# A change to a kernel

A Trainium2 kernel in raw Bass. Each change is traced through the code before it is run; then its result is given, and at the end why.

## The inputs

From the reference program:

~~~python
kernel_name = 'mk_xattn_ffn_d1_seqx_r2_444e0b'
~~~

The reference program's inputs, by name, type and shape:

~~~text
x: float32 [4, 2048, 512]
ctx_512: float32 [4, 77, 256]
L0_xattn_Wq: float32 [512, 512]
L0_xattn_bq: float32 [512]
L0_xattn_Wk: float32 [256, 512]
L0_xattn_bk: float32 [512]
L0_xattn_Wv: float32 [256, 512]
L0_xattn_bv: float32 [512]
L0_xattn_Wo: float32 [512, 512]
L0_xattn_bo: float32 [512]
L0_ffn_gate_w: float32 [8, 512]
L0_ffn_expert_w: float32 [8, 512, 512]
~~~

## The kernel

This version passes the check below. Parts that the changes do not touch are left out, as marked.

~~~python
import math
from contextlib import ExitStack
import concourse.bass as bass
from concourse import mybir
F32, F32R, F16, BF16, I32 = (mybir.dt.float32, mybir.dt.float32r, mybir.dt.float16,
                             mybir.dt.bfloat16, mybir.dt.int32)
ALU = mybir.AluOpType
ACT = mybir.ActivationFunctionType
X = mybir.AxisListType.X
P = 128
B, LQ, DM = 4, 2048, 512
LK, DC = 77, 256
H = 16
DK = DM // H
E = 8
EPS = 1e-5
KT = DM // P
CT = DC // P
HG = P // DK
TPC = 4
CH = TPC * P
NCHUNK = B * LQ // CH
CPB = NCHUNK // B
P_DVE = 2
KR = 3 * DK + 1
VR = 96
VC = DK + 1
NTOK = B * LQ
REGION = NTOK + P
ROW = DM + 3
C_RSTD, C_NMR, C_ID = DM, DM + 1, DM + 2
NTILE = NTOK // P + E
UNROLL = 8
SCALE = 1.0 / float(DK) ** 0.5
TOP = 16384.0
def order(text):
    names = [(w.rstrip("0123456789"), w) for w in text.split()]
    return [(kind, *(int(d) for d in w[len(kind):])) for kind, w in names]
STEPS = order("""
    T0 T1 NM C0 T2 C1 T3 O0 C2 S00 S01 Q0 S02 S03 O1 S10 M00 C3 S11 M01 Q1 S12 PV0 S13 M02 GC M03 M10 S20 S21 M11 M12
    O2 M13 S22 S23 Q2 R S30 S31 PV1 M20 Q3 S32 M21 S33 M22 PV2 M23 O3 M30 GX PV3 M31 M32 M33
""")
VECTOR = order("""
    T0 T1 NM C0 T2 C1 K T3 O0 B0 P00 P01 C2 Q0 O1 M00 B1 L0 C3 M01 L1 P10 P11 L2 Q1 M02 GC M03 L3 M10 M11 H P20 LE P21
    M12 V0 O2 M13 B2 Q2 R V1 M20 SL P30 Q3 M21 M22 M23 V2 P31 O3 M30 B3 GX VE M31 M32 M33 V3
""")
SCALAR = order("""
    T0 T1 C0 T2 C1 T3 S00 S01 C2 Q0 S02 S03 C3 S10 S11 Q1 S12 S13 S20 S21 S22 S23 Q2 X0 S30 S31 Q3 S32 X1 X2 S33 X3
""")
GPSIMD = order("""
    A0 A1 A2 P02 P03 A3 P12 P13 F P22 P23 P32 P33 G D
""")
STEPS_LAST = order("""
    NM C0 C1 C2 C3 O0 S00 S01 O1 S02 S03 O2 S10 S11 GC O3 S12 S13 E00 E01 S20 S21 R PV0 E02 E03 S22 S23 E10 E11
    PV1 S30 S31 E12 E13 S32 S33 E20 E21 PV2 E22 E23 PV3
""")
VECTOR_LAST = order("""
    NM C0 C1 C2 C3 O0 B0 P00 P01 O1 B1 O2 B2 P10 GC H O3 B3 VE P11 E00 E01 P20 R SL V0 E02 E03 P21 E10 E11 V1 P30 E12
    E13 P31 E20 E21 V2 E22 E23 V3
""")
SCALAR_LAST = order("""
    C0 C1 C2 C3 S00 S01 S02 S03 S10 S11 S12 S13 E00 E01 S20 S21 E02 E03 S22 S23 E10 E11 S30 S31 E12 E13 S32 S33
    E20 E21 E22 E23
""")
STEPS_END = order("""
    C0 C1 C2 C3 E30 O0 E31 GC E32 O1 R E33 O2 E40 E41 O3 E42 E43 E50 E51 E52 E53 E60 E61 E62 E63 E70 E71 E72 E73
""")
VECTOR_END = order("""
    C0 C1 C2 C3 E30 O0 B0 E31 GC H E32 O1 B1 R PD SL E33 TA O2 B2 E40 E41 O3 B3 VE TB E42 E43 E50 E51 E52 E53
    E60 E61 E62 E63 E70 E71 E72 E73
""")
SCALAR_END = order("""
    C0 C1 C2 C3 E30 E31 E32 E33 E40 E41 E42 E43 E50 E51 E52 E53 E60 E61 E62 E63 E70 E71 E72 E73
""")
FRONT, CORE, TAIL = {"T", "Q", "M", "GX"}, {"NM", "S", "PV", "P", "V", "K", "A"}, {"C", "O", "GC", "R", "B", "H", "VE", "SL", "G", "D"}
NEXT = {"X", "L", "LE", "F"}
BANKED = {"T", "C", "NM", "Q", "M", "O", "GX", "GC", "R", "E"}
SPLIT = {"T", "C", "Q", "E"}
WB, SB = 4, 2
def steps_of(front, core, tail, new=False, table=STEPS):
    return [s for s in table if (s[0] in FRONT and front) or (s[0] in CORE and core) or (s[0] in TAIL and tail)
            or (s[0] in NEXT and new)]
assert VECTOR.index(("GC",)) < VECTOR.index(("GX",))
assert STEPS[-1] == ("M", KT - 1, TPC - 1)
for _pe, _dve, _act in ((STEPS, VECTOR, SCALAR), (STEPS_LAST, VECTOR_LAST, SCALAR_LAST), (STEPS_END, VECTOR_END, SCALAR_END)):
    for _kinds, _table in ((BANKED, _dve), (SPLIT, _act)):
        assert [s for s in _pe if s[0] in _kinds] == [s for s in _table if s[0] in _kinds]
ENDINGS = {id(STEPS): (STEPS_LAST, STEPS_END), id(VECTOR): (VECTOR_LAST, VECTOR_END),
           id(SCALAR): (SCALAR_LAST, SCALAR_END)}
class Chunk:
    def __init__(self, b, c):
        self.b, self.c = b, c
    def plus(self, k):
        return Chunk(self.b, self.c + k)
    @property
    def static(self):
        return isinstance(self.b, int)
    @property
    def n(self):
        return self.b * CPB + self.c
    @property
    def slot(self):
        return self.c % CPB
    @property
    def batch(self):
        return self.b + self.c // CPB
    def is_(self, k):
        return self.static and self.n == k
    def steps(self, table=STEPS):
        i = self.n if self.static else 1
        if i >= NCHUNK - 1 and id(table) in ENDINGS:
            return ENDINGS[id(table)][i - NCHUNK + 1]
        return steps_of(i < NCHUNK - 1, 0 <= i < NCHUNK, i >= 1, i < NCHUNK - 2, table)
    def number(self, what, kinds):
# ... lines 115 to 117 left out
        k = own.index(what)
        if self.is_(-1):
            return k
        if self.is_(0):
            return first + k
        if self.is_(NCHUNK):
            before = len([s for s in STEPS_LAST if s[0] in kinds])
            return first + second + full * (NCHUNK - 2) + before + k
        return (self.n - 1) * full + (first + second + k)
def build(nc, x, ctx, Wq, bq, Wk, bk, Wv, bv, Wo, bo, gate_w, expert_w, out):
    es = ExitStack()
    sems = {}
    def sb(name, shape, dt=F32, stack=es):
        return stack.enter_context(nc.sbuf_tensor(name, shape, dt))
    def sem(name):
        if name not in sems:
            sems[name] = es.enter_context(nc.semaphore(name))
        return sems[name]
    def wait_alone(eng, name, value):
        eng.wait_ge(sem(name), value)
        eng.sem_inc(sem("waited_alone"))
    def steps(eng, name):
        n = [0]
        def do(ins):
            n[0] += 1
            ins.then_inc(sem(name), 1)
            eng.wait_ge(sem(name), n[0])
        return do
    rows = nc.dram_tensor("rows_by_expert", [E * REGION + 2 * P, ROW], F32)
    rows = rows.ap()
    k_st = nc.dram_tensor("key_stacks", [3 * DK, H, B + 1, LK], F32).ap()
# ... lines 149 to 153 left out
    S_WQ, S_WO, S_G, S_V, S_WG, S_E = range(6)
# ... lines 155 to 163 left out
    slot = sb("slot", [P, 2, TPC], I32)
    attention = ExitStack()
    def sa(name, shape, dt=F32):
        return sb(name, shape, dt, attention)
# ... lines 168 to 177 left out
    bo_rep = sa("bo_rep", [P, DM])
# ... lines 179 to 203 left out
    SLOT = 2 * KT * DM * 2
    def at(name, shape, dt, where, more=0):
        return nc.alloc_sbuf_tensor_at(name, shape, dt, offset=low + place[where] + more)
    def slot_at(name, shape, dt, k, more=0):
        return at(name, shape, dt, "experts", k * SLOT + more)
    xt = [slot_at(f"xt_{c}", [P, TPC, DM], F32, k) for c, k in ((0, 1), (1, 2), (2, 0))]
# ... lines 210 to 217 left out
    def row_factors(m, pool, do):
        par = m.slot % 2
        wait_alone(pool, "ln2_stats", m.n + 1)
        do(nc.gpsimd.tensor_tensor(pay[:, par, :, C_RSTD], ve2[:], pows[:, 0, :], ALU.pow))
        do(nc.gpsimd.tensor_tensor(mv2[:, :, 1], mv2[:, :, 0], pay[:, par, :, C_RSTD], ALU.mult))
        nc.gpsimd.tensor_scalar(pay[:, par, :, C_NMR], mv2[:, :, 1], -1.0, None, ALU.mult)\
            .then_inc(sem("pay_stats"), 1)
    def scatter(m, pool):
        par = m.slot % 2
        wait_alone(pool, "slot_ready", m.n + 1)
        wait_alone(pool, "pay_stats", m.n + 2)
        for t in range(TPC):
            nc.gpsimd.indirect_dma_start(
                out=rows, out_offset=bass.IndirectOffsetOnAxis(ap=slot[:, par, t:t + 1], axis=0),
                in_=pay[:, par, t, :], in_offset=None).then_inc(sem(f"scattered{par}"), 16)
    def load_keys(sp, b):
        sp.dma_start(k_next[0:3 * DK, :, :].bitcast(F32), k_st[:, :, bass.ds(b, 1), :].rearrange("p h a s -> p h (a s)"))\
            .then_inc(sem("keys_in"), 16)
    def build_k(b):
        nc.vector.wait_ge(sem("keys_in"), 16 * (b + 1))
        for j in range(HG):
            src = k_next[0:DK, j:H:HG, :].bitcast(F32)
            ins = nc.vector.tensor_copy(k_cur[j * DK:(j + 1) * DK, :, j * LK:(j + 1) * LK], src)
        ins.then_inc(sem("k_built"), 1)
    def stack_k(tt, b):
        wait_alone(tt, "k_built", b + 1)
        tt.tensor_copy(k_now[0:3 * DK, :, :], k_next[0:3 * DK, :, :].bitcast(F32)).then_inc(sem("stack_built"), 1)
    def copy_v(b):
        for dst, src in zip(v_now, v_all):
            ins = nc.vector.tensor_copy(dst[:], src[:, bass.ds(b, 1), :, :].rearrange("p a h k -> p (a h) k"))
        ins.then_inc(sem("v_built"), 1)
    with ExitStack() as st:
        def sp_(name, shape, dt=F32):
            return sb(name, shape, dt, st)
# ... lines 252 to 257 left out
        BQ, BK, BO, BV = range(4)
# ... lines 259 to 269 left out
        M_CX, M_WV = 6, 7
        onesf = sp_("onesf", [P, P])
        NB = 8
        bank = [st.enter_context(nc.psum_tensor(f"prep{i}", [P, 512], F32)) for i in range(NB)]
# ... lines 274 to 280 left out
        def ready(eng, *u):
            if u in by_dve:
                eng.wait_ge(sem("prep_dve"), by_dve.index(u) + 1)
            else:
                eng.wait_ge(sem("prep_act"), by_act.index(u) + 1)
        @blk.sync
        def _(sp):
            def load(dst, src, name):
                sp.dma_start(dst, src).then_inc(sem(name), 16)
            def by_feature(v):
                return v.rearrange("(t p) -> p t", p=P)
# ... lines 292 to 329 left out
            def reduce_max():
                c0, c1 = reductions.pop(0)
                pool.wait_ge(sem("mx_in"), 3 - len(reductions))
                nc.gpsimd.partition_all_reduce(mx[:, c0:c1], mx[:, c0:c1], P, bass.bass_isa.ReduceOp.max)\
                    .then_inc(sem("mx_out"), 1)
# ... lines 335 to 361 left out
            def sum_of(dst, pairs):
                for n, (a, b_) in enumerate(pairs):
                    ins = nc.tensor.matmul(dst, a, b_, start=n == 0, stop=n == len(pairs) - 1)
                return ins
# ... lines 366 to 415 left out
        def _(act):
# ... lines 417 to 419 left out
            def scaled(dst, src, col):
                act.wait_ge(sem(f"scale{col}"), 1)
                return nc.scalar.activation(dst, src, ACT.Identity, scale=scl[:, col:col + 1])
            def filled(*u):
                act.wait_ge(sem("prep_filled"), uses.index(u) + 1)
                return bank[uses.index(u) % NB]
# ... lines 426 to 459 left out
            for t in range(TPC):
                nc.scalar.activation(xn[:, t, :], xt[0][:, t, :], ACT.Identity, scale=rstd[:, t:t + 1],
                                     bias=nmr[:, t:t + 1]).then_inc(sem("xn_ready"), 1)
        @blk.vector
        def _(dve):
            do = steps(dve, "dve_prep")
            XY = mybir.AxisListType.XY
            def scales(c):
                col = slice(c, c + 1)
                do(nc.vector.tensor_scalar(mx[:, col], mx[:, col], 1e-25, None, ALU.max))
                do(nc.vector.tensor_scalar(inv[:, col].bitcast(I32), mx[:, col].bitcast(I32), 0x7F800000, None,
                                           ALU.bitwise_and))
                do(nc.vector.tensor_scalar(inv[:, col], inv[:, col], 1.0 / TOP, None, ALU.mult))
                do(nc.vector.reciprocal(scl[:, col], inv[:, col]))
                dve.sem_inc(sem(f"scale{c}"))
            def bound(c, a, b, terms):
                do(nc.vector.tensor_tensor(mx[:, c:c + 1], mx[:, a:a + 1], mx[:, b:b + 1], ALU.mult))
                do(nc.vector.tensor_scalar(mx[:, c:c + 1], mx[:, c:c + 1], float(terms), None, ALU.mult))
            def absmax(col, src, rows=P):
                return nc.vector.tensor_reduce(mx[0:rows, col:col + 1], src, XY, ALU.max,
                                               apply_absolute_value=True)
            def lo(dst, src, scale, hi):
                return nc.vector.scalar_tensor_tensor(out=dst, in0=src, scalar=scale, in1=hi, op0=ALU.mult,
                                                      op1=ALU.subtract)
# ... lines 484 to 491 left out
            def after_cx():
                dve.wait_ge(sem("ld_cx"), 16)
                absmax(M_CX, cx[:], LK)
                dve.wait_ge(sem("ld_wv"), 16)
                absmax(M_WV, craw["v"][:]).then_inc(sem("mx_in"), 1)
            def before_k():
                absmax(S_G, gT[:])
            def before_v():
                dve.wait_ge(sem("mx_out"), 1)
                bound(S_V, M_CX, M_WV, DC)
                scales(S_V)
                dve.wait_ge(sem("ld_wo"), 16)
                absmax(S_WO, wraw["o"][:]).then_inc(sem("mx_in"), 1)
            def wq_max():
                dve.wait_ge(sem("ld_wq"), 16)
                absmax(S_WQ, wraw["q"][:]).then_inc(sem("mx_in"), 1)
                dve.wait_ge(sem("mx_out"), 2)
                scales(S_WO)
                scales(S_G)
                bound(S_WG, S_WO, S_G, DM)
                scales(S_WG)
                dve.wait_ge(sem("mx_out"), 3)
                scales(S_WQ)
            def wo_lo():
                dve.wait_ge(sem("wo_hi"), 1)
                lo(wo[1][:], wraw["o"][:], scl[:, S_WO:S_WO + 1], wo[0][:])
            def wq_lo():
                dve.wait_ge(sem("wq_hi"), 1)
                lo(wq[1][:], wraw["q"][:], scl[:, S_WQ:S_WQ + 1], wq[0][:])
            def gate_split():
                do(nc.vector.tensor_scalar(gt[:, :, 0, :], gT[:], scl[:, S_G:S_G + 1], None, ALU.mult))
                lo(gt[:, :, 1, :], gT[:], scl[:, S_G:S_G + 1], gt[:, :, 0, :])
                nc.vector.tensor_scalar(bq_s[:], bvec[:, BQ, :], scl[:, S_WQ:S_WQ + 1], None, ALU.mult)
                nc.vector.tensor_scalar(exp_scale[:], inv[:, S_WQ:S_WQ + 1], SCALE, None, ALU.mult)
                nc.vector.tensor_tensor(inv_y[:], inv[:, S_WO:S_WO + 1], inv[:, S_V:S_V + 1], ALU.mult)
                nc.vector.tensor_tensor(inv_gc[:], inv[:, S_WG:S_WG + 1], inv[:, S_V:S_V + 1], ALU.mult)
            def chunk_0():
                dve.wait_ge(sem("x_in0"), 16)
                for t in range(TPC):
                    last = nc.vector.bn_stats(bst[:, t, :], xt[0][:, t, :])
                do(last)
                for t in range(TPC):
                    last = nc.vector.bn_aggr(mv[:, t, :], bst[:, t, :])
                do(last)
                nc.vector.tensor_scalar(ve[:], mv[:, :, 1], EPS, None, ALU.add).then_inc(sem("ln_stats"), 1)
            jobs = {("cx", 0): after_cx, ("g",): before_k, ("k", KT - 1): before_v, vs[0]: wq_max, vs[1]: gate_split,
                    ("wgT",): chunk_0, ("bo",): wo_lo, vs[3]: wq_lo}
# ... lines 539 to 580 left out
    def load_rows(sp, t, u):
        first = sp.value_load(tab[0:1, 0, bass.ds(t, 1)], min_val=0, max_val=E * REGION)
        sp.dma_start(row[:, u, :], rows[bass.ds(first, P), :]).then_inc(sem(f"row_in{u}"), 16)
    with ExitStack() as st:
# ... lines 585 to 591 left out
        def late(name, shape, dt=F32):
            size = 4 * math.prod(shape[1:])
            used_up[0] += -(-size // 32) * 32
            assert used_up[0] <= 16384 - 576
            return at(name, shape, dt, "q_st", used_up[0] - -(-size // 32) * 32)
# ... lines 597 to 605 left out
        which = late("which", [P, NTILE])
# ... lines 607 to 610 left out
        sbank = [st.enter_context(nc.psum_tensor(f"scoresT{c}", [P, 512], F32)) for c in range(SB)]
        obank = st.enter_context(nc.psum_tensor("pv", [P, TPC, 256], F32))
        wbank = [st.enter_context(nc.psum_tensor(f"work{c}", [P, 512], F32)) for c in range(WB)]
# ... lines 614 to 616 left out
        def use(i, *what):
            return i.number(what, BANKED)
        def bank_of(i, *what):
            j = i if i.static else Chunk(0, 1)
            return wbank[j.number(what, BANKED) % WB]
        def iterations(eng, iteration):
            iteration(Chunk(0, -1))
            iteration(Chunk(0, 0))
            with eng.Fori(0, B - 1) as b:
                for c in range(CPB):
                    iteration(Chunk(b, c + 1))
            for c in range(CPB):
                iteration(Chunk(B - 1, c + 1))
        def has_ln(i):
            return not i.static or i.n + 2 < NCHUNK
        class OwnCount:
            def __init__(self, per):
                self.per, self.before, self.done = per, 0, 0
            def begin(self, i):
                if not i.static:
                    if i.c == 1:
                        self.before += self.done
                    else:
                        assert self.done == self.per, self.done
                    self.base = (i.n - 1) * self.per + self.before
                else:
                    self.before += self.done + (self.per * (CPB * (B - 1) - 1) if i.n == NCHUNK - 3 else 0)
                    self.base = self.before
                self.done = 0
            def value(self):
                return self.base + self.done
        def p_lo(tt, eng, i, g, j):
            wait_alone(eng, "exp_done", H * i.n + g * HG + j + 1 + SB)
            return tt.tensor_tensor(pp[1][0:LK, g % 2, j, :], pf[:, j, :], pp[0][0:LK, g % 2, j, :], ALU.subtract)
        @blk.sync
        def _(sp):
            def pass_expert(e):
                sp.wait_ge(sem("e_summed"), e - 1)
                sp.dma_start(pay[:, e % 2, :, 0:DM], expert_w[e].rearrange("(t p) h -> p t h", p=P))\
                    .then_inc(sem(f"e_pre{e % 2}"), 16)
            def iteration(i):
                if not i.is_(-1) and not i.is_(NCHUNK):
                    sp.wait_ge(sem("work_used"), use(i, "NM") + 1)
                    sp.dma_start(q_st[3 * DK:KR, :, :].bitcast(F32), nmT[:].bitcast(F32))\
                        .then_inc(sem("max_stacked"), 16)
                if i.is_(0):
                    pass_expert(KT)
                    pass_expert(KT + 1)
                if not i.static or 1 <= i.n <= NCHUNK - 3:
                    n = i.plus(2)
                    wait_alone(sp, "work_used", use(i.plus(-1), "O", TPC - 1) + 1)
                    sp.dma_start(xt[n.slot][:],
                                 xv[bass.ds(n.n, 1), :, :, :].rearrange("a p t d -> p (a t) d"))\
                        .then_inc(sem(f"x_in{n.slot}"), 16)
                if i.slot == 0 and 0 <= (i.n if i.static else 1) < NCHUNK:
                    wait_alone(sp, "stack_built", i.batch + 1)
                    load_keys(sp, i.batch + 1)
                for kind, *at in i.steps():
                    if kind == "Q":
                        g, = at
                        if g % 2 and not i.is_(-1):
                            wait_alone(sp, "scores_ready", H * i.n + (g + 1) * HG)
                        if g % 2 or i.static:
                            sp.wait_ge(sem("work_used"), use(i, "Q", g) + 1)
                        for part, half in ((0, 0), (1, 1), (2, 0)) if g % 2 else ():
                            for j in range(HG):
                                sp.dma_start(
                                    q_st[part * DK:(part + 1) * DK, (g - 1) * HG + j:(g + 1) * HG:HG, :].bitcast(F32),
                                    q[half][j * DK:(j + 1) * DK, g - 1:g + 1, :].bitcast(F32))\
                                    .then_inc(sem(f"q_stacked{g // 2}"), 16)
                        if g < 2 and (i.is_(-1) or i.is_(0)):
                            pass_expert((i.n + 1) * KT + g + 2)
                if i.is_(NCHUNK - 1):
                    sp.wait_ge(sem("work_used"), use(i.plus(-1), "M", KT - 1, TPC - 1) + 1)
                    sp.wait_ge(sem("max_stacked"), 16 * NCHUNK)
                    for half in range(2):
                        sp.wait_ge(sem(f"q_stacked{half}"), 16 * 3 * HG * NCHUNK)
                    for e in range(E - 1):
                        sp.dma_start(er[e][:], expert_w[e].rearrange("(t p) h -> p t h", p=P))\
                            .then_inc(sem(f"e_in{e}"), 16)
            iterations(sp, iteration)
            sp.wait_ge(sem("keys_in"), 16 * (B + 1))
            sp.wait_ge(sem("table_ready"), 1)
            sp.wait_ge(sem("padded"), 16 * (E + 1))
            for par in range(2):
                sp.wait_ge(sem(f"scattered{par}"), 16 * TPC * (NCHUNK // 2) + 16)
            for u in range(UNROLL):
                load_rows(sp, u, u)
        @blk.gpsimd
        def _(pool):
            own = OwnCount(4)
            def do(ins):
                own.done += 1
                ins.then_inc(sem("pool_step"), 1)
                wait_alone(pool, "pool_step", own.value())
            def ln(n):
                wait_alone(pool, "ln_stats", n.n + 1)
                if not n.is_(0):
                    wait_alone(pool, "xn_ready", TPC * n.n)
                nc.gpsimd.tensor_tensor(std[:, n.slot % 2, :], ve[:], pows[:, 1, :], ALU.pow)
                do(nc.gpsimd.tensor_tensor(rstd[:], ve[:], pows[:, 0, :], ALU.pow))
                do(nc.gpsimd.tensor_tensor(nmr[:], mv[:, :, 0], rstd[:], ALU.mult))
                nc.gpsimd.tensor_scalar(nmr[:], nmr[:], -1.0, None, ALU.mult).then_inc(sem("factors_ready"), 1)
            def x_plus_bo(i, t):
                if t == 0 and not i.is_(0):
                    wait_alone(pool, "xn_ready", TPC * (i.n + 1))
                nc.gpsimd.tensor_tensor(xt[i.slot][:, t, :], xt[i.slot][:, t, :], bo_rep[:], ALU.add)\
                    .then_inc(sem("x_plus_bo"), 1)
            def iteration(i):
                own.begin(i)
                for kind, *at in i.steps(GPSIMD):
                    if kind == "F":
                        ln(i.plus(2))
                    elif kind == "A":
                        x_plus_bo(i, *at)
                    elif kind == "P":
                        p_lo(nc.gpsimd, pool, i, *at).then_inc(sem("p_lo_pool"), 1)
                        if at == [KT - 1, HG - 1] and i.slot == CPB - 1 and not i.is_(NCHUNK - 1):
                            stack_k(nc.gpsimd, i.plus(1).batch)
                    elif i.is_(NCHUNK):
                        pass
                    elif kind == "G":
                        row_factors(i.plus(-1), pool, do)
                    else:
                        scatter(i.plus(-1), pool)
            spare = rows[E * REGION + P:E * REGION + 2 * P, :]
            for par in range(2):
                nc.gpsimd.dma_start(spare[:, par * 2 * TPC:(par + 1) * 2 * TPC], pows[:].rearrange("p a t -> p (a t)"))\
                    .then_inc(sem(f"scattered{par}"), 16)
            for p_ in pp:
                nc.gpsimd.memset(p_[:], 0.0).then_inc(sem("p_clear"), 1)
            iterations(pool, iteration)
            wait_alone(pool, "scores_ready", H * NCHUNK)
            do = steps(pool, "pool_experts")
            do(nc.gpsimd.iota(region[:], pattern=[[REGION, E]], base=0, channel_multiplier=0,
                              allow_small_or_imprecise_dtypes=True))
            do(nc.gpsimd.iota(row_p[:], pattern=[[0, 1]], base=0, channel_multiplier=1,
                              allow_small_or_imprecise_dtypes=True))
            do(nc.gpsimd.iota(tile[:], pattern=[[1, NTILE]], base=0, channel_multiplier=0,
                              allow_small_or_imprecise_dtypes=True))
            do(nc.gpsimd.memset(zrow[:], 0.0))
            do(nc.gpsimd.memset(zrow[:, C_ID:C_ID + 1].bitcast(I32), 1 << 20))
            pool.nop().then_inc(sem("e_consts"), 1)
            nc.gpsimd.dma_start(rows[E * REGION:E * REGION + P, :], zrow[:]).then_inc(sem("padded"), 16)
            pool.wait_ge(sem("pads_ready"), 1)
            for e in range(E):
                nc.gpsimd.indirect_dma_start(
                    out=rows, out_offset=bass.IndirectOffsetOnAxis(ap=pads[:, e:e + 1], axis=0),
                    in_=zrow[:], in_offset=None).then_inc(sem("padded"), 16)
            last = Chunk(B - 1, CPB - 1)
            row_factors(last, pool, do)
            scatter(last, pool)
            pool.wait_ge(sem("padded"), 16 * (E + 1))
            for par in range(2):
                pool.wait_ge(sem(f"scattered{par}"), 16 * TPC * (NCHUNK // 2) + 16)
        @blk.tensor
        def _(pe):
            HL = ((0, 0), (1, 0), (0, 1))
            def product(dst, a, bm, first=True, final=True):
                for n, (ia, ib) in enumerate(HL):
                    ins = nc.tensor.matmul(dst, a[ia], bm[ib], start=first and n == 0, stop=final and n == 2)
                return ins
            def used(i, *what):
                pe.wait_ge(sem("work_used"), use(i, *what) + 1)
            def transposed(ps, src):
                for k in range(KT):
                    ins = nc.tensor.transpose(ps[:, k * P:(k + 1) * P], src[:, k * P:(k + 1) * P], ident[:])
                return ins
            def scores(i, g, j):
                n = g * HG + j
                if n == 0:
                    pe.wait_ge(sem("max_stacked"), 16 * (i.n + 1))
                if j == 0 and g % 2 == 0:
                    pe.wait_ge(sem(f"q_stacked{g // 2}"), 16 * 3 * HG * (i.n + 1))
                pe.wait_ge(sem("exp_done"), H * i.n + n + 1)
                if n == 0:
                    pe.wait_ge(sem("stack_built"), i.batch + 1)
                nc.tensor.matmul(sbank[n % SB][0:LK, :], k_now[0:KR, n, :], q_st[0:KR, n, :], start=True, stop=True)\
                    .then_inc(sem("scores_ready"), 1)
            def values(i, g):
                G = KT * i.n + g
                if g == 0:
                    pe.wait_ge(sem("v_built"), i.batch + 1)
                pe.wait_ge(sem("p_lo_ready"), P_DVE * (G + 1) + HG)
                pe.wait_ge(sem("p_lo_pool"), (HG - P_DVE) * (G + 1) + HG)
                pe.wait_ge(sem("normalised"), G + 1)
                for t in range(TPC):
# ... lines 804 to 809 left out
            def banked(i, kind, *at):
                k = use(i, kind, *at)
                if not (i.is_(-1) and k < WB):
                    pe.wait_ge(sem("work_used"), k - WB + 1)
                ps = bank_of(i, kind, *at)
                if kind == "T":
                    pe.wait_ge(sem("xn_ready"), i.plus(1).n * TPC + at[0] + 1)
                    return transposed(ps, xn[:, at[0], :])
                if kind == "C":
# ... lines 819 to 884 left out
            def iteration(i):
                for kind, *at in i.steps():
                    if kind == "S":
                        scores(i, *at)
                    elif kind == "PV":
                        values(i, *at)
                    else:
                        banked(i, kind, *at).then_inc(sem("work_filled"), 1)
            iterations(pe, iteration)
        @blk.scalar
        def _(act):
            act.nop().then_inc(sem("exp_done"), SB)
            def normalised_x(n, t):
                if t == 0:
                    act.wait_ge(sem("factors_ready"), n.n + 1)
                nc.scalar.activation(xn[:, t, :], xt[n.slot][:, t, :], ACT.Identity, scale=rstd[:, t:t + 1],
                                     bias=nmr[:, t:t + 1]).then_inc(sem("xn_ready"), 1)
            def sum_expert(n):
                act.wait_ge(sem(f"e_pre{n % 2}"), 16 * (n // 2 + 1))
                w = pay[:, n % 2, :, 0:DM]
                nc.scalar.activation(w, w, ACT.Abs, accum_out=e_sum[:, n:n + 1]).then_inc(sem("e_summed"), 1)
            def iteration(i):
                for kind, *at in i.steps(SCALAR):
                    if kind == "X":
                        act.wait_ge(sem("work_filled"), use(i, "T", *at) + 1)
                        normalised_x(i.plus(2), *at)
                    elif kind in SPLIT:
                        act.wait_ge(sem("work_filled"), use(i, kind, *at) + 1)
                        ps = bank_of(i, kind, *at)
                        if kind == "E":
                            e, k = at
                            if (e, k) == (0, 0):
                                act.wait_ge(sem("e_scale"), 1)
                                act.wait_ge(sem("work_used"), use(i, "O", TPC - 1) + 1)
                            ins = nc.scalar.activation(e_w[:, e, 0, k, :], ps[:, :], ACT.Identity,
                                                       scale=scl[:, S_E:S_E + 1])
                        elif kind == "Q":
                            ins = nc.scalar.activation(q[0][:, at[0], :], ps[:, :], ACT.Identity,
                                                       bias=bq_s[:, at[0]:at[0] + 1])
                        else:
                            dst = (xnT if kind == "T" else cT)[0][:, :, at[0] * P:(at[0] + 1) * P]
                            ins = nc.scalar.activation(dst, ps[:, :].rearrange("p (k n) -> p k n", k=KT), ACT.Copy)
                        ins.then_inc(sem("hi_ready"), 1)
                        if kind == "Q" and (i.is_(-1) or i.is_(0)):
                            sum_expert((i.n + 1) * KT + at[0])
                    elif kind == "S":
                        g, j = at
                        G = KT * i.n + g
                        if j == 0:
                            act.wait_ge(sem("values_ready"), G + 1)
                        if j < P_DVE:
                            act.wait_ge(sem("p_lo_ready"), P_DVE * (G - 1) + j + 1 + HG)
                        else:
                            act.wait_ge(sem("p_lo_pool"), (HG - P_DVE) * (G - 1) + j - P_DVE + 1 + HG)
                        n = g * HG + j
                        if i.is_(0) and n == 0:
                            act.wait_ge(sem("p_clear"), 2)
                        act.wait_ge(sem("scores_ready"), H * i.n + n + 1)
                        nc.scalar.activation(pf[:, j, :], sbank[n % SB][0:LK, :], ACT.Exp, scale=exp_scale[0:LK, :])
                        nc.scalar.activation(pp[0][0:LK, g % 2, j, :], sbank[n % SB][0:LK, :], ACT.Exp,
                                             scale=exp_scale[0:LK, :]).then_inc(sem("exp_done"), 1)
            iterations(act, iteration)
        @blk.vector
        def _(dve):
            own = OwnCount(19)
            def mark(ins):
                own.done += 1
                ins.then_inc(sem("dve_step"), 1)
            def do(ins):
                mark(ins)
                dve.wait_ge(sem("dve_step"), own.value())
# ... lines 956 to 960 left out
            def ln_stats(n, t):
                if t == 0:
                    dve.wait_ge(sem(f"x_in{n.slot}"), 16 * (n.batch + 1))
                ins = nc.vector.bn_stats(bst[:, t, :], xt[n.slot][:, t, :])
                if t == TPC - 1:
                    mark(ins)
            def ln_end(n):
                wait_alone(dve, "dve_step", own.value())
                if not n.is_(0):
                    wait_alone(dve, "factors_ready", n.n)
                for t in range(TPC):
                    ins = nc.vector.bn_aggr(mv[:, t, :], bst[:, t, :])
                do(ins)
                nc.vector.tensor_scalar(ve[:], mv[:, :, 1], EPS, None, ALU.add).then_inc(sem("ln_stats"), 1)
            def ln(n):
                for t in range(TPC):
                    ln_stats(n, t)
                ln_end(n)
            def lo(i, kind, at, *more):
# ... lines 980 to 987 left out
                if kind == "Q":
                    ins = nc.vector.scalar_tensor_tensor(out=q[1][:, at, :], in0=ps[:, :], scalar=bq_s[:, at:at + 1],
                                                         in1=q[0][:, at, :].bitcast(F32), op0=ALU.add,
                                                         op1=ALU.subtract)
                else:
# ... lines 993 to 995 left out
                ins.then_inc(sem("work_used"), 1)
            def normalise(i, g):
                dve.wait_ge(sem("values_ready"), KT * i.n + g + 1 + 2)
                o = obank[:, :, 0:HG * VC].rearrange("p t (j k) -> p t j k", j=HG)
                do(nc.vector.reciprocal(den[:], o[:, :, :, DK]))
                nc.vector.tensor_tensor(cc[:, :, g * P:(g + 1) * P].rearrange("p t (j k) -> p t j k", j=HG),
                                        o[:, :, :, 0:DK], den[:].unsqueeze(3).to_broadcast([P, TPC, HG, DK]), ALU.mult)\
                    .then_inc(sem("normalised"), 1)
            def halves(ps):
                return ps[:, 0:TPC * 2 * E].rearrange("p (t s e) -> p t e s", t=TPC, s=2)
            def by_tile(ps):
                return ps[:, 0:TPC * E].rearrange("p (t e) -> p t e", t=TPC)
            def banked(i, kind, *at):
                dve.wait_ge(sem("work_filled"), use(i, kind, *at) + 1)
                ps = bank_of(i, kind, *at)
                if kind == "M":
                    g, t = at
                    return nc.vector.tensor_reduce(negmax[:, t, g * HG:(g + 1) * HG],
                                                   ps[:, 0:HG * LK].rearrange("p (j s) -> p j s", j=HG), X, ALU.max,
                                                   negate=True)
                if kind == "NM":
                    return nc.vector.tensor_copy(nmT[:], ps[0:H, :])
                if kind == "GX":
                    n = i.plus(1).slot
                    do(nc.vector.tensor_reduce(gx[:, n % 2], halves(ps), X, ALU.add))
                    do(nc.vector.tensor_tensor(gx[:, n % 2], gx[:, n % 2], std[:, n % 2, :].unsqueeze(2)
                                               .to_broadcast([P, TPC, E]), ALU.mult))
                    return nc.vector.scalar_tensor_tensor(out=gx[:, n % 2], in0=gx[:, n % 2], scalar=inv[:, S_G:S_G + 1],
                                                          in1=gate_c[:].unsqueeze(1).to_broadcast([P, TPC, E]),
                                                          op0=ALU.mult, op1=ALU.add)
                m = i.plus(-1)
                par = m.slot % 2
                if kind == "O":
                    t, = at
                    if t == 0:
                        dve.wait_ge(sem(f"scattered{par}"), 16 * TPC * (m.b * (CPB // 2) + m.c // 2) + 16)
                    dve.wait_ge(sem("x_plus_bo"), TPC * m.n + t + 1)
                    return nc.vector.scalar_tensor_tensor(out=pay[:, par, t, 0:DM], in0=ps[:, :], scalar=inv_y[:],
                                                          in1=xt[m.slot][:, t, :], op0=ALU.mult, op1=ALU.add)
                if kind == "GC":
                    do(nc.vector.tensor_reduce(lg[:], halves(ps), X, ALU.add))
                    return nc.vector.scalar_tensor_tensor(out=lg[:], in0=lg[:], scalar=inv_gc[:], in1=gx[:, m.slot % 2],
                                                          op0=ALU.mult, op1=ALU.add)
                do(nc.vector.tensor_tensor(lg[:], by_tile(ps), base[:].unsqueeze(1).to_broadcast([P, TPC, E]),
                                           ALU.add))
                if i.is_(NCHUNK - 3):
                    expert_max(ps)
                if i.is_(NCHUNK - 2):
                    expert_scale(ps)
                return nc.vector.tensor_tensor(base[:], ps[:, TPC * E:(TPC + 1) * E], base[:], ALU.add)
            once = steps(dve, "dve_experts")
            def expert_max(ps):
                once(nc.vector.tensor_reduce(mx_1[:], ps[0:1, P:2 * P], X, ALU.max))
                once(nc.vector.tensor_scalar(mx_1[:], mx_1[:], 1e-25, None, ALU.max))
                once(nc.vector.tensor_scalar(mx_1[:].bitcast(I32), mx_1[:].bitcast(I32), 0x7F800000, None,
                                             ALU.bitwise_and))
                nc.vector.tensor_copy(mx_2[:], mx_1[:]).then_inc(sem("e_max"), 1)
            def expert_scale(ps):
                c = slice(S_E, S_E + 1)
                once(nc.vector.tensor_scalar(inv[:, c], ps[:, P:P + 1], 1.0 / TOP, None, ALU.mult))
                nc.vector.reciprocal(scl[:, c], inv[:, c]).then_inc(sem("e_scale"), 1)
            def pad_rows(i):
                dve.wait_ge(sem("e_consts"), 1)
                dve.wait_ge(sem("work_used"), use(i, "R") + 1)
                once(nc.vector.tensor_scalar(padf[:], base[:], row_p[:], None, ALU.add))
                nc.vector.tensor_copy(pads[:], padf[:]).then_inc(sem("pads_ready"), 1)
            def tiles_of_experts(i):
                once(nc.vector.tensor_tensor(ntf[:], base[:], region[:], ALU.subtract))
                once(nc.vector.tensor_scalar(ntf[:], ntf[:], float(P - 1), None, ALU.add))
                once(nc.vector.tensor_copy(nti[:], ntf[:]))
                once(nc.vector.tensor_scalar(nti[:], nti[:], 7, None, ALU.logical_shift_right))
                once(nc.vector.tensor_copy(ntf[:], nti[:]))
                once(nc.vector.tensor_scalar(jump[:], ntf[:], -float(P), float(REGION), ALU.mult, ALU.add))
                once(nc.vector.tensor_copy(cum[:], ntf[:]))
                for e in range(1, E):
                    once(nc.vector.tensor_tensor(cum[:, e:e + 1], cum[:, e:e + 1], cum[:, e - 1:e], ALU.add))
            def table(i):
                every = [P, NTILE, E]
                once(nc.vector.tensor_tensor(ge[:], tile[:].unsqueeze(2).to_broadcast(every),
                                             cum[:].unsqueeze(1).to_broadcast(every), ALU.is_ge))
                once(nc.vector.tensor_tensor(moved[:], ge[:], jump[:].unsqueeze(1).to_broadcast(every), ALU.mult))
                once(nc.vector.tensor_reduce(which[:], ge[:], X, ALU.add))
                once(nc.vector.tensor_reduce(start[:], moved[:], X, ALU.add))
                once(nc.vector.scalar_tensor_tensor(out=start[:], in0=tile[:], scalar=float(P), in1=start[:],
                                                    op0=ALU.mult, op1=ALU.add))
                once(nc.vector.tensor_scalar(start[:], start[:], float(E * REGION), None, ALU.min))
                once(nc.vector.tensor_scalar(which[:], which[:], float(E - 1), None, ALU.min))
                nc.vector.tensor_copy(tab[:, 0, :], start[:])
                nc.vector.tensor_copy(tab[:, 1, :], which[:]).then_inc(sem("table_ready"), 1)
            def one_hot(i):
                dve.wait_ge(sem("work_used"), use(i, "GC") + 1)
                do(nc.vector.tensor_reduce(lmax[:], lg[:], X, ALU.max))
                do(nc.vector.tensor_tensor(lg[:], lg[:], lmax[:].unsqueeze(2).to_broadcast([P, TPC, E]), ALU.is_ge))
                do(nc.vector.tensor_tensor(lg[:], lg[:], weight8[:].unsqueeze(1).to_broadcast([P, TPC, E]), ALU.mult))
                do(nc.vector.tensor_reduce(lmax[:], lg[:], X, ALU.max))
                nc.vector.tensor_tensor(oh[:], lg[:], lmax[:].unsqueeze(2).to_broadcast([P, TPC, E]), ALU.is_equal)\
                    .then_inc(sem("one_hot"), 1)
            def ln2_stats(i, t):
                dve.wait_ge(sem("work_used"), use(i, "O", t) + 1)
                ins = nc.vector.bn_stats(bst2[:, t, :], pay[:, i.plus(-1).slot % 2, t, 0:DM])
                if t == TPC - 1:
                    mark(ins)
            def ln2_end(i):
                wait_alone(dve, "dve_step", own.value())
                wait_alone(dve, "pay_stats", i.n)
                for t in range(TPC):
                    ins = nc.vector.bn_aggr(mv2[:, t, :], bst2[:, t, :])
                do(ins)
                nc.vector.tensor_scalar(ve2[:], mv2[:, :, 1], EPS, None, ALU.add).then_inc(sem("ln2_stats"), 1)
            def slots(i):
                par = i.plus(-1).slot % 2
                dve.wait_ge(sem("work_used"), use(i, "R") + 1)
                do(nc.vector.tensor_tensor(lg[:], lg[:], oh[:], ALU.mult))
                do(nc.vector.tensor_reduce(slotf[:], lg[:], X, ALU.add))
                nc.vector.tensor_copy(slot[:, par, :], slotf[:])
                do(nc.vector.tensor_copy(pay[:, par, :, C_ID].bitcast(I32), token[:]))
                nc.vector.tensor_scalar(token[:], token[:], float(CH), None, ALU.add).then_inc(sem("slot_ready"), 1)
            own_parts = {
                "P": lambda i, g, j: p_lo(nc.vector, dve, i, g, j).then_inc(sem("p_lo_ready"), 1), "V": normalise, "B": ln2_stats, "VE": ln2_end, "H": one_hot, "SL": slots,
                "PD": pad_rows, "TA": tiles_of_experts, "TB": table,
                "L": lambda i, t: ln_stats(i.plus(2), t), "LE": lambda i: ln_end(i.plus(2)),
            }
            def iteration(i):
                own.begin(i)
                if i.is_(-1):
                    ln(Chunk(0, 1))
                if i.is_(NCHUNK - 3):
                    dve.wait_ge(sem("e_summed"), E)
                    nc.vector.tensor_reduce(mx_e[:], e_sum[:], X, ALU.max).then_inc(sem("e_max"), 1)
                for kind, *at in i.steps(VECTOR):
                    if kind in SPLIT:
                        lo(i, kind, *at)
                    elif kind in BANKED:
                        banked(i, kind, *at).then_inc(sem("work_used"), 1)
                    elif kind == "K":
                        if i.slot == CPB - 1 and not i.is_(NCHUNK - 1):
                            dve.wait_ge(sem("work_used"), use(i.plus(-1), "M", KT - 1, TPC - 1) + 1)
                            build_k(i.plus(1).batch)
                    elif kind in NEXT and i.is_(-1):
                        pass
                    else:
                        own_parts[kind](i, *at)
                        if (kind, *at) == ("V", KT - 1) and i.slot == CPB - 1 and not i.is_(NCHUNK - 1):
                            copy_v(i.plus(1).batch)
            iterations(dve, iteration)
    U = UNROLL
    with ExitStack() as st:
# ... lines 1143 to 1145 left out
        tbank = [st.enter_context(nc.psum_tensor(f"mt{i}", [P, 512], F32)) for i in range(2)]
        obank2 = [st.enter_context(nc.psum_tensor(f"mo{i}", [P, 512], F32)) for i in range(2)]
        blk = st.enter_context(nc.Block())
        assert NTILE % U == 0
        def tiles(eng, body):
            with eng.Fori(0, NTILE // U - 1) as k:
                for u in range(U):
                    body(k * U + u, k, u)
            for u in range(U):
                body(NTILE - U + u, NTILE // U - 1, u)
        def has(t):
            return not isinstance(t, int) or t < NTILE
        @blk.sync
        def _(sp):
            with sp.Fori(1, NTILE // U) as k:
                for u in range(U):
                    sp.wait_ge(sem(f"out{u}"), 16 * k)
                    load_rows(sp, k * U + u, u)
        @blk.gpsimd
        def _(pool):
            def add(t, u):
                wait_alone(pool, "xn2_ready", t + 1)
                nc.gpsimd.tensor_tensor(row[:, u, 0:DM], row[:, u, 0:DM], xn2[:, u, :], ALU.add)\
                    .then_inc(sem("sum_ready"), 1)
            def body(t, k, u):
                if has(t + 1):
                    add(t + 1, (u + 1) % U)
                wait_alone(pool, "res_ready", t + 1 + 2)
                nc.gpsimd.indirect_dma_start(
                    out=out_rows, out_offset=bass.IndirectOffsetOnAxis(ap=row[:, u, C_ID:C_ID + 1].bitcast(I32), axis=0),
                    in_=res[:, u, :], in_offset=None, bounds_check=NTOK - 1, oob_is_err=False)\
                    .then_inc(sem(f"out{u}"), 16)
# ... lines 1178 to 1182 left out
        def _(pe):
            HL = ((0, 0), (1, 0), (0, 1))
            def tr(t, u):
                pe.wait_ge(sem("xn2_ready"), t + 1)
                pe.wait_ge(sem("t_used"), t + 1)
                for k in range(KT):
                    ins = nc.tensor.transpose(tbank[u % 2][:, k * P:(k + 1) * P], xn2[:, u, k * P:(k + 1) * P],
                                              ident[:])
                ins.then_inc(sem("t_filled"), 1)
            def mm(t, u):
                e = pe.value_load(tab[0:1, 1, bass.ds(t, 1)], min_val=0, max_val=E - 1)
                pe.wait_ge(sem("t_used"), t + 1 + 2)
                pe.wait_ge(sem("res_ready"), t + 1)
                for k in range(KT):
                    for n, (ia, ib) in enumerate(HL):
                        w = e_w[:, bass.ds(e, 1), ib, k, :].rearrange("p a n -> p (a n)")
                        ins = nc.tensor.matmul(obank2[u % 2][:, :], x2T[ia][:, u % 2, k, :], w,
                                               start=k == 0 and n == 0, stop=k == KT - 1 and n == 2)
                ins.then_inc(sem("o_filled"), 1)
            def body(t, k, u):
                if has(t + 1):
                    tr(t + 1, (u + 1) % U)
                mm(t, u)
# ... lines 1206 to 1208 left out
        def _(act):
            act.nop().then_inc(sem("o_filled"), 2)
            def body(t, k, u):
                act.wait_ge(sem("t_filled"), t + 1)
                act.wait_ge(sem("o_filled"), t + 1)
                nc.scalar.activation(x2T[0][:, u % 2, :, :], tbank[u % 2][:, :].rearrange("p (k n) -> p k n", k=KT),
                                     ACT.Copy).then_inc(sem("t_hi"), 1)
            tiles(act, body)
        @blk.vector
        def _(dve):
            dve.nop().then_inc(sem("t_used"), 2)
            dve.nop().then_inc(sem("res_ready"), 2)
            def norm(t, loads, u):
                dve.wait_ge(sem(f"row_in{u}"), 16 * loads)
                nc.vector.tensor_scalar(xn2[:, u, :], row[:, u, 0:DM], row[:, u, C_RSTD:C_RSTD + 1],
                                        row[:, u, C_NMR:C_NMR + 1], ALU.mult, ALU.add).then_inc(sem("xn2_ready"), 1)
            def lo(t, u):
                dve.wait_ge(sem("t_hi"), t + 1)
                nc.vector.tensor_tensor(x2T[1][:, u % 2, :, :], tbank[u % 2][:, :].rearrange("p (k n) -> p k n", k=KT),
                                        x2T[0][:, u % 2, :, :], ALU.subtract).then_inc(sem("t_used"), 1)
            def body(t, k, u):
                if has(t + 2):
                    norm(t + 2, k + (u + 2) // U + 1, (u + 2) % U)
                if has(t + 1):
                    lo(t + 1, (u + 1) % U)
                dve.wait_ge(sem("o_filled"), t + 1 + 2)
                dve.wait_ge(sem("sum_ready"), t + 1)
                nc.vector.scalar_tensor_tensor(out=res[:, u, :], in0=obank2[u % 2][:, :], scalar=inv[:, S_E:S_E + 1],
                                               in1=row[:, u, 0:DM], op0=ALU.mult, op1=ALU.add)\
                    .then_inc(sem("res_ready"), 1)
# ... lines 1239 to 1244 left out
_INS = ['x', 'ctx_512', 'L0_xattn_Wq', 'L0_xattn_bq', 'L0_xattn_Wk', 'L0_xattn_bk', 'L0_xattn_Wv', 'L0_xattn_bv',
        'L0_xattn_Wo', 'L0_xattn_bo', 'L0_ffn_gate_w', 'L0_ffn_expert_w']
def kernel(**inputs):
# ... lines 1248 to 1252 left out
    for name in _INS:
        a = _np.ascontiguousarray(inputs[name])
        arrays[f"in_{name}"] = a
        args.append(nc.dram_tensor(f"in_{name}", a.shape, mybir.dt.from_np(a.dtype), kind="ExternalInput").ap())
    args.append(nc.dram_tensor("out_0", (B, LQ, DM), F32, kind="ExternalOutput").ap())
# ... lines 1258 to 1261 left out
~~~

## The check

Each version is built for the chip and then run in the instruction-level simulator with its race detector on. The run must end, and the outputs must be finite and agree with the reference within bounds. A version can fail by a data race, a semaphore race, a deadlock, NaN or inf, wrong values, a read of memory that it has not written, or a refusal by the build. The simulator fills memory that was never written with NaN and refuses most reads of bytes that still belong to an earlier tile.

## Change 1, to the kernel above

~~~diff
--- before.py
+++ after.py
@@ -21,7 +21,7 @@
 CH = TPC * P
 NCHUNK = B * LQ // CH
 CPB = NCHUNK // B
-P_DVE = 2
+P_DVE = 0
 KR = 3 * DK + 1
 VR = 96
 VC = DK + 1
@@ -41,22 +41,21 @@
     O2 M13 S22 S23 Q2 R S30 S31 PV1 M20 Q3 S32 M21 S33 M22 PV2 M23 O3 M30 GX PV3 M31 M32 M33
 """)
 VECTOR = order("""
-    T0 T1 NM C0 T2 C1 K T3 O0 B0 P00 P01 C2 Q0 O1 M00 B1 L0 C3 M01 L1 P10 P11 L2 Q1 M02 GC M03 L3 M10 M11 H P20 LE P21
-    M12 V0 O2 M13 B2 Q2 R V1 M20 SL P30 Q3 M21 M22 M23 V2 P31 O3 M30 B3 GX VE M31 M32 M33 V3
+    T0 T1 NM C0 T2 C1 K T3 O0 B0 C2 Q0 O1 M00 B1 L0 C3 M01 L1 L2 Q1 M02 GC M03 L3 M10 M11 H LE M12 V0 O2 M13 B2 Q2 R
+    V1 M20 SL Q3 M21 M22 M23 V2 O3 M30 B3 GX VE M31 M32 M33 V3
 """)
 SCALAR = order("""
     T0 T1 C0 T2 C1 T3 S00 S01 C2 Q0 S02 S03 C3 S10 S11 Q1 S12 S13 S20 S21 S22 S23 Q2 X0 S30 S31 Q3 S32 X1 X2 S33 X3
 """)
 GPSIMD = order("""
-    A0 A1 A2 P02 P03 A3 P12 P13 F P22 P23 P32 P33 G D
+    A P00 P01 P02 P03 P10 P11 P12 P13 F P20 P21 P22 P23 P30 P31 P32 P33 G D
 """)
 STEPS_LAST = order("""
     NM C0 C1 C2 C3 O0 S00 S01 O1 S02 S03 O2 S10 S11 GC O3 S12 S13 E00 E01 S20 S21 R PV0 E02 E03 S22 S23 E10 E11
     PV1 S30 S31 E12 E13 S32 S33 E20 E21 PV2 E22 E23 PV3
 """)
 VECTOR_LAST = order("""
-    NM C0 C1 C2 C3 O0 B0 P00 P01 O1 B1 O2 B2 P10 GC H O3 B3 VE P11 E00 E01 P20 R SL V0 E02 E03 P21 E10 E11 V1 P30 E12
-    E13 P31 E20 E21 V2 E22 E23 V3
+    NM C0 C1 C2 C3 O0 B0 O1 B1 O2 B2 GC H O3 B3 VE E00 E01 R SL V0 E02 E03 E10 E11 V1 E12 E13 E20 E21 V2 E22 E23 V3
 """)
 SCALAR_LAST = order("""
     C0 C1 C2 C3 S00 S01 S02 S03 S10 S11 S12 S13 E00 E01 S20 S21 E02 E03 S22 S23 E10 E11 S30 S31 E12 E13 S32 S33
@@ -717,11 +716,10 @@
                 do(nc.gpsimd.tensor_tensor(rstd[:], ve[:], pows[:, 0, :], ALU.pow))
                 do(nc.gpsimd.tensor_tensor(nmr[:], mv[:, :, 0], rstd[:], ALU.mult))
                 nc.gpsimd.tensor_scalar(nmr[:], nmr[:], -1.0, None, ALU.mult).then_inc(sem("factors_ready"), 1)
-            def x_plus_bo(i, t):
-                if t == 0 and not i.is_(0):
-                    wait_alone(pool, "xn_ready", TPC * (i.n + 1))
-                nc.gpsimd.tensor_tensor(xt[i.slot][:, t, :], xt[i.slot][:, t, :], bo_rep[:], ALU.add)\
-                    .then_inc(sem("x_plus_bo"), 1)
+            def x_plus_bo(i):
+                wait_alone(pool, "xn_ready", TPC * (i.n + 1))
+                nc.gpsimd.dma_start(xt[i.slot][:], bo_rep[:].unsqueeze(1).to_broadcast([P, TPC, DM]), accum_op=ALU.add)\
+                    .then_inc(sem("x_plus_bo"), 16)
             def iteration(i):
                 own.begin(i)
                 for kind, *at in i.steps(GPSIMD):
@@ -1029,7 +1027,7 @@
                     t, = at
                     if t == 0:
                         dve.wait_ge(sem(f"scattered{par}"), 16 * TPC * (m.b * (CPB // 2) + m.c // 2) + 16)
-                    dve.wait_ge(sem("x_plus_bo"), TPC * m.n + t + 1)
+                    dve.wait_ge(sem("x_plus_bo"), 16 * (m.n + 1))
                     return nc.vector.scalar_tensor_tensor(out=pay[:, par, t, 0:DM], in0=ps[:, :], scalar=inv_y[:],
                                                           in1=xt[m.slot][:, t, :], op0=ALU.mult, op1=ALU.add)
                 if kind == "GC":
~~~

### Trace

1. The diff, hunk by hunk.
- `P_DVE` 2 → 0: wait values on `p_lo_ready` and `p_lo_pool` in `values` and in the scalar `S` branch.
- `VECTOR`, `VECTOR_LAST`: every `P` step removed; other steps kept.
- `GPSIMD`: `A0..A3` become one `A`; `P00 P01 P10 P11 P20 P21 P30 P31` added.
- `x_plus_bo`: four Pool adds on `xt[i.slot]` become one `nc.gpsimd.dma_start(..., accum_op=ALU.add)` from broadcast `bo_rep`; `x_plus_bo` rises by 16; the `xn_ready` wait also runs for chunk 0.
- `O` in the vector `banked`: waits `16 * (m.n + 1)` for every t.

2. Do the table asserts hold? `P` is in neither `BANKED` nor `SPLIT`. The new `VECTOR` banked order is T0 T1 NM C0 T2 C1 T3 O0 C2 Q0 O1 M00 C3 M01 Q1 M02 GC M03 M10 M11 M12 O2 M13 Q2 R M20 Q3 M21 M22 M23 O3 M30 GX M31 M32 M33, as in `STEPS`. `VECTOR_LAST` keeps NM C0–C3 O0 O1 O2 GC O3 E00 E01 R E02 … E23, as in `STEPS_LAST`. `order("A")` gives `("A",)`, and `x_plus_bo(i, *at)` then takes no t. The build asserts pass.

3. Do the `P` counts still work? With 0, the scalar wait is always `4*(G-1)+j+1+4` = 4G+j+1. G=0 asks 1..4; G=1, j=0 asks 5, which is the four starting credits plus P00. The old code asked 3 and 4 of `p_lo_pool` at G=0, so four credits must already exist; the lines that post them are left out. PE asks `4*(G+1)+4`: 8 at G=0, the credits plus P00..P03. Its `p_lo_ready` wait becomes a constant 4, consistent with the old scalar demand for 4 at G=0, j=1. `p_lo` itself waits for the right `exp_done`, H·n+4g+j+3. Last chunk, G=63: 260 = 256+4. The counts are consistent.

4. Does removing DVE's `P` lose a needed count or wait? `p_lo` on DVE never called `mark`, so `OwnCount(19)` is unaffected. On Pool, `do` still runs four times: two in `ln`, two in `row_factors`. The waits removed from DVE are the `exp_done` ones. `normalise` has its own `values_ready` wait, and `copy_v` follows V3, so neither rested on them. For `pp[1]`, the overwrite of half g%2 follows the exp of the same slot, which waited `values_ready` G+1 (two credits, so PV of G-2). That reuse is closed.

5. Can the longer Pool list deadlock? `F` comes after P13 and waits for DVE's `LE`, which follows M11 and H. PE before M11 needs PV0 (P00..P03) and S20, S21, which need exp through S13. S13's exp needs P03 for `pf[:,3]`. The scalar S20 and S21 need P10 and P11. All of these precede `F` on Pool. P20 follows `F`, and nothing before `LE` needs it. `stack_k` still follows P33. No cycle appears in the printed lines.

6. Is the accumulate DMA legal? It is issued from Pool, and the Trainium skill ties accumulation during DMA to SWDGE; both sides are fp32 SBUF. Destination elements are each named once; only the source repeats, which the skill allows. Shapes are [128, 4, 512] on both sides. Legality closes.

7. Are the bytes of `xt[i.slot]` safe around it? Earlier readers: ScalarE's `normalised_x`, closed by `xn_ready` at `TPC*(i.n+1)`; DVE's `bn_stats`, which lie before `ln_stats`, `factors_ready` and so `xn_ready`. For chunk 0 the wait is 4, posted by the four activations of the preparation. The load of chunk i+2 waits for the O3 of its own slot's earlier tenant. Those orders hold if O's own wait proves the add has landed, the next question.

8. Does `dve.wait_ge(sem("x_plus_bo"), 16 * (m.n + 1))` prove that DMA m landed? All 16 chunks' DMAs share one semaphore. Before, Pool compute instructions each posted 1 at completion; now each transfer posts 16 from engines that finish independently. The skill's DMA page says that when two in-flight DMAs share one semaphore, a wait meant for the first can be filled by increments of the second. So the point to settle is whether DMA m+1 can be issued before DMA m is complete.

9. Trace the Pool queue. Iteration 0: `A` waits `xn_ready` ≥ 4, issues DMA 0. P00..P33 wait on `exp_done` of chunk 0; `F` waits on statistics of chunk 2. At i=0 `tail` is false, so `G` and `D` are absent. Iteration 1: `A` waits `xn_ready` ≥ 8, posted by the scalar X steps of iteration -1, and issues DMA 1. Does any of these depend on DMA 0? Its only consumer is O of m=0, in DVE's iteration 1. Chunk 0's exp, scores and M steps use `q_st`, `k_now` and `pf`, not the summed `xt[0]`. No printed wait before DMA 1 covers DMA 0's completion.

10. A middle trip, i=5: `A` issues DMA 5. `G` runs `row_factors` of chunk 4, which waits `ln2_stats` 5, hence VE after O3 of m=4, hence `x_plus_bo` ≥ 80, i.e. DMA 4. At i=6, `A` issues DMA 6, with DMA 5 unproven. DVE's O0 in iteration 6 waits 96, meant as DMAs 0..5; say 80 + 10 from DMA 5 + 6 from DMA 6 also gives 96. The same holds to i=15.

11. Could the shared queue supply the order? The skill says that DMAs on one engine or queue are not ordered in completion and that nothing orders the 16 engines. Program order on Pool fixes only the issue. Other streams here keep a semaphore per slot: `x_in{slot}`, `scattered{par}`, `e_pre{par}`; `x_plus_bo` alone has one for a pair that can overlap. The finding stands: a wait that different increments can meet.

12. Consequence for data: were the count filled early, O would read `xt` while the accumulate writes it, a data race following from the same fault. In time a whole chunk of attention separates the two DMAs, so values would most likely be right; the defect is in proven order.

13. Weighing: tables, `P` counts, Pool order and DMA legality hold. The fault met first is the `x_plus_bo` wait for chunk 0 (value 16), since DMA 1 is unordered with it. It rests on missing order rather than on timing, so a race detector should report a semaphore race. The remaining doubt is whether the simulator treats one Pool queue as completing in order. The forecast is a semaphore race.

Verdict before the run: it fails with a semaphore race (chance of passing: 20 in 100).

### Result

The version failed with a semaphore race.

~~~text
SemaphoreRace: DVE (I-8599) waits for semaphore $172 x_plus_bo >= 16, which can be met by Pool (I-1073) (incremented it to 16) and also by Pool (I-1147) (incremented it to 32): on hardware the wait may pass after either.
~~~

## Trying a fix

Steps 8 to 10 found this fault: DVE I-8599 is an `O` wait on $172 `x_plus_bo` >= 16, Pool I-1073 is DMA 0 (to 16), and I-1147 is DMA 1 (to 32), issued without proof that DMA 0 landed. A semaphore per chunk parity separates them.

~~~diff
--- before.py
+++ after.py
@@ -720,5 +720,5 @@
                 wait_alone(pool, "xn_ready", TPC * (i.n + 1))
                 nc.gpsimd.dma_start(xt[i.slot][:], bo_rep[:].unsqueeze(1).to_broadcast([P, TPC, DM]), accum_op=ALU.add)\
-                    .then_inc(sem("x_plus_bo"), 16)
+                    .then_inc(sem(f"x_plus_bo{i.slot % 2}"), 16)
             def iteration(i):
                 own.begin(i)
@@ -1028,5 +1028,5 @@
                     if t == 0:
                         dve.wait_ge(sem(f"scattered{par}"), 16 * TPC * (m.b * (CPB // 2) + m.c // 2) + 16)
-                    dve.wait_ge(sem("x_plus_bo"), 16 * (m.n + 1))
+                    dve.wait_ge(sem(f"x_plus_bo{par}"), 16 * (m.b * (CPB // 2) + m.c // 2 + 1))
                     return nc.vector.scalar_tensor_tensor(out=pay[:, par, t, 0:DM], in0=ps[:, :], scalar=inv_y[:],
                                                           in1=xt[m.slot][:, t, :], op0=ALU.mult, op1=ALU.add)
~~~

DMA m+2 follows `G` of iteration m+1, whose `ln2_stats` wait follows all four `O` waits on DMA m. Thus increments on one parity are ordered. The counts are 16 for chunks 0 and 1, 32 for 2 and 3, up to 128 for 14 and 15. One more semaphore is needed, likely available. A fault in the moved `P` steps or their left-out credits could still appear, but the printed counts agree, so a pass is likely. Chance of passing: 87 in 100.

The patched version passed the check.

The run confirms that a semaphore per chunk parity passes the check with `P_DVE = 0`, the moved `P` steps and the accumulating DMA kept; the patched version was not run on a chip. The patch cures the fault: two neighbouring DMAs may still overlap, and nothing is given up but one more semaphore. That the semaphore would be available was a guess, since allocations lie in left-out lines; the build accepted it.

## Why change 1 failed

The rule is in the message and in the Trainium skill's DMA page: when two in-flight DMAs share a semaphore, a count below their full total does not show which of them has landed. Before the change the increments came from Pool adds, a strict FIFO compute queue, one per add.

A chip is exposed too: the skill records stale reads on trn2 from this sharing, and `O` could read `xt` mid-accumulate. How often is not run.

The trace in hindsight. Step 9 decided it: no Pool wait between DMA 0 and DMA 1 covers DMA 0; step 8 supplied the rule and step 10 the arithmetic, 80 + 10 + 6 = 96. Step 10 grants too much where it reads `x_plus_bo` ≥ 80 as "i.e. DMA 4": DMA 5 is already issued by then, so its increments can help to fill the 80 before all of DMA 4 has landed, which is the same fault.

Step 11 is false where it says "`x_plus_bo` alone has one for a pair that can overlap": `padded` also takes nine DMAs that can overlap, but is waited on only at the full 16 * 9 = 144. `scattered{par}` takes four DMAs a chunk and `q_stacked{half}` twelve, which can overlap too, and their waits ask for whole groups.

Step 9 is most likely wrong on one side point: the matmuls of the `M` steps are left out, but `M00` comes before `Q1`, after which `q_st` is filled, and `build_k` waits for `M33` before it writes `k_cur`, so they would read `k_cur` and not `q_st` or `k_now`. The finding does not rest on it.

Step 3 rested on left-out lines for the four starting credits. The patched version keeps those counts and the accumulating DMA and passes, which settles steps 3, 5 and 6 for the checker. The failing result already closes step 13's doubt: the checker does not assume that one Pool queue completes in order. Step 12's guess about values is not run.

To carry over. When compute instructions that post a semaphore are replaced by DMAs, check whether the next DMA on that semaphore can be issued before the earlier one is proved to have landed; if so, the intermediate counts no longer identify a transfer.
